# A change to a kernel

A Trainium2 kernel in raw Bass. Each change is traced through the code before it is run; then its result is given, and at the end why.

## The inputs

The reference program's inputs, by name, type and shape:

~~~text
L0_attn_a_x: float32 [1, 2048, 128]
L0_attn_a_Wq: float32 [128, 128]
L0_attn_a_Wk: float32 [128, 128]
L0_attn_a_Wv: float32 [128, 128]
L0_attn_a_Wo: float32 [128, 128]
L0_attn_b_qkv_w: float32 [128, 384]
L0_attn_b_qkv_b: float32 [384]
L0_attn_b_out_w: float32 [128, 128]
L0_attn_b_out_b: float32 [128]
L0_ffn_ln1_g: float32 [128]
L0_ffn_ln1_b: float32 [128]
L0_ffn_Wqkv: float32 [128, 384]
L0_ffn_bqkv: float32 [384]
L0_ffn_Wo: float32 [128, 128]
L0_ffn_bo: float32 [128]
L0_ffn_ln2_g: float32 [128]
L0_ffn_ln2_b: float32 [128]
L0_ffn_gate_w: float32 [128, 8]
L0_ffn_W1: float32 [8, 128, 512]
L0_ffn_b1: float32 [8, 512]
L0_ffn_W2: float32 [8, 512, 128]
L0_ffn_b2: float32 [8, 128]
L0_ffn_rW1: float32 [128, 512]
L0_ffn_rb1: float32 [512]
L0_ffn_rW2: float32 [512, 128]
L0_ffn_rb2: float32 [128]
L0_ffn_coef_w: float32 [128, 2]
L0_ffn_coef_b: float32 [2]
~~~

## The kernel

This version passes the check below. Parts that the changes do not touch are left out, as marked.

~~~python
from contextlib import ExitStack
import concourse.bass as bass
from concourse import mybir
from concourse.alu_op_type import AluOpType as ALU
F32, BF16 = mybir.dt.float32, mybir.dt.bfloat16
ACT = mybir.ActivationFunctionType
AX = mybir.AxisListType
P = 128
T, D, H, DH = 2048, 128, 16, 8
TILES = T // P
CHUNK = 512
CT = CHUNK // P
CHUNKS = T // CHUNK
QUAD = 4
QUADS = H // QUAD
PAIRS = H // 2
SLOT = 64
MCOL = 48
FFN, EXPERTS = 512, 8
NE = EXPERTS + 1
FC = FFN // P
SCALE = DH ** -0.5
MASKED = -1e30
UNIT = 1024
LEAD = 18
NQ = 4
Q_PARTS = (0, 0, 1, 1, 0, 2)
K_PARTS = (0, 1, 0, 1, 2, 0)
E1 = DH + 1
def attention_schedule(causal):
    keys = [CT * (b + 1) if causal else TILES for b in range(NQ)]
    start = [sum(keys[:b]) for b in range(NQ + 1)]
    steps = start[NQ]
    units = []
    for b in range(NQ):
        for tt in range(CT):
            seen = (CT * b + tt + 1) * P if causal else T
            for part in range(-(-seen // UNIT)):
                for h in range(QUAD):
                    width = min(UNIT, seen - UNIT * part)
                    units.append((b, tt, h, part, width, causal and UNIT * part + width == seen))
    assert len(units) % 2 == 0
    work = [u[4] for u in units]
    place = [sum(work[:k]) * steps // sum(work) for k in range(len(units))]
    first = [next(i for i, u in enumerate(units) if u[0] == b) for b in range(NQ)]
    last = [max(i for i, u in enumerate(units) if u[0] == b) for b in range(NQ)]
    sched = []
    for s in range(-LEAD - 2, steps):
        e = {"units": [], "jobs": [], "chain": []}
        for ahead in (0, 1):
            for k, u in enumerate(units):
                if ahead * steps + place[k] - LEAD == s:
                    e["units"].append((ahead, len(units) * ahead + k, *u))
                    if k == last[u[0]]:
                        e["chain"].append(e["units"][-1])
            for b in range(NQ):
                if s == ahead * steps + place[first[b]] - LEAD - 2:
                    e["jobs"].append(("qa", ahead, b))
                if s == ahead * steps + start[b] - 1:
                    e["jobs"].append(("qb", ahead, b))
        for b in range(NQ - 1):
            if s == start[b + 1] + 2:
                e["jobs"].append(("ctx", 0, b))
        sched.append(e)
    return keys, start, steps, len(units), sched[:LEAD + 2], sched[LEAD + 2:]
def build(nc, x, a_wq, a_wk, a_wv, a_wo, l_wqkv, l_bqkv, l_wo, l_bo, ln1_g, ln1_b, f_wqkv, f_bqkv,
          f_wo, f_bo, ln2_g, ln2_b, gate_w, w1, b1, w2, b2, rw1, rb1, rw2, rb2, coef_w, coef_b, out):
    top = ExitStack()
    def sb(name, cols, dt=F32, parts=P):
        return top.enter_context(nc.sbuf_tensor(name, [parts, cols], dt))
    def sem(name):
        return top.enter_context(nc.semaphore(name))
    made = {}
    def phase_sems(phase, names):
        if phase in made:
            with nc.Block() as block:
                @block.sync
                def _(sp):
                    for h in made[phase].values():
                        sp.sem_clear(h)
        else:
            made[phase] = {n: sem(f"{phase}_{n}") for n in names}
        return made[phase]
    X = sb("X", T)
    U = sb("U", T)
    XH = sb("XH", T)
    QT = sb("QT", TILES * H * SLOT, BF16)
    KT = sb("KT", PAIRS * T, BF16)
    V = sb("V", T)
    AR = sb("AR", 19456)
    W2S = sb("W2S", NE * FC * D)
    IDF = sb("IDF", P)
    IDB = sb("IDB", P, BF16)
    MQK = sb("MQK", P, BF16)
    MKQ = sb("MKQ", P, BF16)
    UPTO = sb("UPTO", P)
    ONES = sb("ONES", P)
    MHALF = sb("MHALF", TILES)
    AW = sb("AW", 4 * D)
    LW = sb("LW", 4 * D)
    FW = sb("FW", 4 * D)
    LB = sb("LB", 4 * D)
    FB = sb("FB", 4 * D)
    GB = sb("GB", 4)
    GC = sb("GC", EXPERTS + 2)
    GCB = sb("GCB", EXPERTS + 2)
    RANK = sb("RANK", EXPERTS)
# ... lines 108 to 110 left out
    MV = sb("MV", CT * 2)
    VE = sb("VE", CT)
    RSTD = sb("RSTD", CT)
    MX = sb("MX", NQ * CT * QUAD * 2)
    NM = sb("NM", 2 * CT * QUAD)
    RC = sb("RC", CT * QUAD)
    PS = top.enter_context(nc.psum_tensor("PS", [P, 8 * 512], F32))
    def bank(i, n=1):
        return PS[:, 512 * i:512 * (i + n)]
    def arena(at, cols, dt=F32):
        words = cols if dt == F32 else cols // 2
        v = AR[:, at:at + words]
        return v if dt == F32 else v.bitcast(dt)
    s_in, s_cst, s_wt, s_wtc = sem("inputs_loaded"), sem("constants_made"), sem("a_weights_turned"), sem("a_weights_kept")
    RAW = arena(0, 4 * D)
    B1R = arena(512, P)
    with nc.Block() as block:
        @block.sync
        def _(sp):
            n = 0
            loads = [(X[:, :].rearrange("p (t d) -> p t d", d=D), x.rearrange("b (t p) d -> p (b t) d", p=P))]
            loads += [(RAW[:, D * i:D * i + D], w) for i, w in enumerate((a_wq, a_wk, a_wv, a_wo))]
            loads += [(LW[:, 0:3 * D], l_wqkv), (LW[:, 3 * D:4 * D], l_wo), (FW[:, 0:3 * D], f_wqkv), (FW[:, 3 * D:4 * D], f_wo)]
            loads += [(LB[:, 0:3 * D], l_bqkv.partition_broadcast(P)), (LB[:, 3 * D:4 * D], l_bo.partition_broadcast(P))]
            loads += [(FB[:, 0:3 * D], f_bqkv.partition_broadcast(P)), (FB[:, 3 * D:4 * D], f_bo.partition_broadcast(P))]
            loads += [(GB[:, i:i + 1], v.rearrange("(p o) -> p o", o=1)) for i, v in enumerate((ln1_g, ln1_b, ln2_g, ln2_b))]
            loads += [(GC[:, 0:EXPERTS], gate_w), (GC[:, EXPERTS:EXPERTS + 2], coef_w),
                      (GCB[:, EXPERTS:EXPERTS + 2], coef_b.partition_broadcast(P))]
# ... lines 139 to 143 left out
            loads += [(w2v[:, EXPERTS, :, :], rw2.rearrange("(c p) d -> p c d", p=P))]
            for dst, src in loads:
                sp.dma_start(dst, src).then_inc(s_in, 16)
                n += 16
            sp.wait_ge(s_in, n)
# ... lines 149 to 171 left out
        def _(pe):
            pe.wait_ge(s_cst, 10 + EXPERTS)
            pe.wait_ge(s_in, 16 * n_loads)
            for i in range(4):
                pe.transpose(bank(0)[:, D * i:D * i + D], RAW[:, D * i:D * i + D], IDF[:, :])
            n = NE * FC
            pe.transpose(bank(1)[:, 0:n], B1R[0:n, :], IDF[0:n, 0:n]).then_inc(s_wt, 1)
        @block.scalar
        def _(act):
            act.wait_ge(s_wt, 1)
            act.copy(AW[:, :], bank(0)).then_inc(s_wtc, 1)
            act.copy(B1T[:, :], bank(1)[:, 0:NE * FC]).then_inc(s_wtc, 1)
        @block.vector
        def _(dve):
            dve.memset(QT[:, :].bitcast(F32), 0.0).then_inc(s_wtc, 1)
    def norm_dve(dve, s, c, j, n, src, dst):
        k = n * c + j
        if k:
            dve.wait_ge(s["xh"], CT * k)
        for i in range(CT):
            dve.bn_stats(ST6[:, 6 * i:6 * i + 6], src[:, bass.ds((CT * c + i) * P, P)]).then_inc(s["st"], 1)
        dve.wait_ge(s["st"], CT * k + CT)
        for i in range(CT):
# ... lines 195 to 197 left out
        for i in range(CT):
            dve.tensor_scalar(dst[:, bass.ds((CT * c + i) * P, P)], src[:, bass.ds((CT * c + i) * P, P)],
                              MV[:, 2 * i:2 * i + 1], RSTD[:, i:i + 1], ALU.subtract, ALU.mult).then_inc(s["xh"], 1)
    def norm_pool(pool, s, k):
        pool.wait_ge(s["mv"], CT * k + CT)
        if k:
            pool.wait_ge(s["xh"], CT * k)
        pool.tensor_scalar(VE[:, :], MV[:, :].rearrange("p (t two) -> p t two", two=2)[:, :, 1], 1e-5, None,
                           ALU.add).then_inc(s["ve"], 1)
        pool.wait_ge(s["ve"], k + 1)
        pool.tensor_tensor(RSTD[:, :], VE[:, :], MHALF[:, 0:CT], ALU.pow).then_inc(s["rstd"], 1)
    def prepare(kind):
        s = phase_sems("prepare", ("st", "mv", "ve", "rstd", "xh", "turned", "xt", "qkv", "qk", "v",
                                            "a0", "r1", "a1", "a2", "tok", "ktp", "kte", "e", "ones", "bias"))
        W = {"a": AW, "f": FW, "l": LW}[kind]
        B = {"a": None, "f": FB, "l": LB}[kind]
        norms = 2 if kind == "f" else 1
        KTOK = [arena(4096 * p // 2 * 1, 4096, BF16) for p in range(2)]
        QK = [arena(4096 + 1024 * p, 1024) for p in range(2)]
        R1 = [arena(6144 + 1024 * p, 1024) for p in range(2)]
        A = [[arena(8192 + 512 * (3 * p + i), 1024, BF16) for i in range(3)] for p in range(2)]
        XT = [arena(11264 + 512 * p, 512) for p in range(2)]
        TB = [bank(0), bank(1)]
        G = [bank(2, 3), bank(5, 3)]
        QF = KT[:, :].bitcast(F32)
        V1 = QT[:, :].bitcast(F32)
        with nc.Block() as block:
            @block.gpsimd
            def _(pool):
                for k in range(norms * CHUNKS):
                    norm_pool(pool, s, k)
                if kind == "f":
                    pool.wait_ge(s["xh"], CT * norms * CHUNKS)
                    pool.tensor_tensor(U[:, :].rearrange("p (t d) -> p t d", d=D), U[:, :].rearrange("p (t d) -> p t d", d=D),
# ... lines 232 to 245 left out
            def _(dve):
# ... lines 247 to 252 left out
                if kind == "l":
                    dve.memset(V1[:, 0:TILES * H * E1], 1.0).then_inc(s["ones"], 1)
                    dve.wait_ge(s["ones"], 1)
                else:
                    for p in range(2):
                        kp = KTOK[p].rearrange("p (n s) -> p n s", s=SLOT)
                        dve.memset(kp[:, :, MCOL:MCOL + 3], 1.0).then_inc(s["ones"], 1)
                        dve.memset(kp[:, :, MCOL + 3:SLOT], 0.0).then_inc(s["ones"], 1)
                for c in range(CHUNKS):
                    p = c % 2
                    src = G[p][:, 0:1024].rearrange("p (i q d) -> p i q d", i=CT, d=D)
                    dst = QK[p].rearrange("p (q i d) -> p i q d", i=CT, d=D)
                    vsrc = G[p][:, 1024:1536]
                    dve.wait_ge(s["qkv"], c + 1)
                    if kind != "l" and c >= 2:
                        dve.wait_ge(s["a0"], c - 1)
                        dve.wait_ge(s["r1"], c - 1)
                    if kind == "l":
                        vdst = V1[:, c * CT * H * E1:(c + 1) * CT * H * E1].rearrange("p (n e) -> p n e", e=E1)[:, :, 0:DH]
                    else:
                        vdst = V[:, c * CHUNK:(c + 1) * CHUNK]
                    if B is None:
                        dve.tensor_copy(dst, src).then_inc(s["qk"], 1)
                        dve.tensor_copy(vdst, vsrc).then_inc(s["v"], 1)
                    else:
                        for i in range(CT):
                            ins = dve.tensor_tensor(dst[:, i], src[:, i], B[:, 0:2 * D].rearrange("p (q d) -> p q d", d=D), ALU.add)
                        ins.then_inc(s["qk"], 1)
                        if kind == "l":
                            for i in range(CT):
                                ins = dve.tensor_tensor(vdst[:, H * i:H * i + H, :],
                                                        vsrc[:, D * i:D * i + D].rearrange("p (h d) -> p h d", d=DH),
                                                        B[:, 2 * D:3 * D].rearrange("p (h d) -> p h d", d=DH), ALU.add)
                        else:
                            ins = dve.tensor_tensor(vdst.rearrange("p (i d) -> p i d", d=D), vsrc.rearrange("p (i d) -> p i d", d=D),
                                                    B[:, 2 * D:3 * D].unsqueeze(1).to_broadcast([P, CT, D]), ALU.add)
                        ins.then_inc(s["v"], 1)
                    if kind == "l":
                        dve.wait_ge(s["qk"], c + 1)
                        dve.tensor_scalar(R1[p], QK[p], 0.0, None, ALU.min).then_inc(s["r1"], 1)
                        dve.wait_ge(s["e"], c + 1)
                        fdst = QF[:, 2 * c * CHUNK:2 * (c + 1) * CHUNK]
                        dve.scalar_tensor_tensor(out=fdst, in0=QK[p], scalar=0.0, in1=A1F[p], op0=ALU.max,
                                                 op1=ALU.add).then_inc(s["tok"], 1)
                        continue
                    qd = QT[:, c * CT * H * SLOT:(c + 1) * CT * H * SLOT].rearrange("p (n s) -> p n s", s=SLOT)
                    kd = KTOK[p].rearrange("p (n s) -> p n s", s=SLOT)
                    dve.wait_ge(s["a2"], c + 1)
                    if c >= 2:
                        dve.wait_ge(s["ktp"], CT * (c - 1))
                    for slot in range(6):
                        for half, (dd, parts) in enumerate(((qd, Q_PARTS), (kd, K_PARTS))):
                            a = A[p][parts[slot]][:, CHUNK * half:CHUNK * half + CHUNK].rearrange("p (n d) -> p n d", d=DH)
                            ins = dve.tensor_copy(dd[:, :, DH * slot:DH * slot + DH], a)
                    ins.then_inc(s["tok"], 1)
            @block.tensor
            def _(pe):
                def turn(c):
                    p = c % 2
                    pe.wait_ge(s["xh"], norms * CT * (c + 1))
                    if c >= 2:
                        pe.wait_ge(s["xt"], c - 1)
                    for i in range(CT):
                        ins = pe.transpose(TB[p][:, P * i:P * i + P], XH[:, (CT * c + i) * P:(CT * c + i + 1) * P], IDF[:, :])
                    ins.then_inc(s["turned"], 1)
                def project(c):
                    p = c % 2
                    pe.wait_ge(s["xt"], c + 1)
                    if c >= 2:
                        if kind == "l":
                            pe.wait_ge(s["v"], c - 1)
                        else:
                            pe.wait_ge(s["kte"], CT * (c - 1))
                    for i in range(CT):
# ... lines 327 to 330 left out
                def turn_k(c):
                    p = c % 2
                    pe.wait_ge(s["tok"], c + 1)
                    if c < 2:
                        pe.wait_ge(s["ones"], 4 if kind == "a" else 4)
                    for i in range(CT):
                        if i == 3:
                            pe.wait_ge(s["kte"], CT * c + 1)
                        dst = G[p][:, 512 * (i % 3):512 * (i % 3) + 512].bitcast(BF16)
                        for j in range(PAIRS):
                            ins = pe.transpose(dst[:, P * j:P * j + P],
                                               KTOK[p][:, (i * PAIRS + j) * P:(i * PAIRS + j + 1) * P], IDB[:, :])
                        ins.then_inc(s["ktp"], 1)
# ... lines 344 to 347 left out
                for c in range(CHUNKS):
                    if c + 2 < CHUNKS:
                        turn(c + 2)
                    if kind != "l":
                        turn_k(c)
                    if c + 2 < CHUNKS:
                        project(c + 2)
            @block.scalar
            def _(act):
                def take_xt(c):
                    p = c % 2
                    act.wait_ge(s["turned"], c + 1)
                    if c >= 2:
                        act.wait_ge(s["qkv"], c - 1)
                    if kind == "f":
                        ins = act.activation(XT[p], TB[p], ACT.Identity, bias=GB[:, 1:2], scale=GB[:, 0:1])
                    else:
                        ins = act.copy(XT[p], TB[p])
                    ins.then_inc(s["xt"], 1)
                take_xt(0)
                take_xt(1)
                for c in range(CHUNKS):
                    p = c % 2
                    if kind == "l":
                        act.wait_ge(s["r1"], c + 1)
                        act.activation(A1F[p], R1[p], ACT.Exp).then_inc(s["e"], 1)
# ... lines 374 to 377 left out
                    if c >= 2:
                        act.wait_ge(s["tok"], c - 1)
                    act.copy(A[p][0], QK[p]).then_inc(s["a0"], 1)
                    if c + 2 < CHUNKS:
                        take_xt(c + 2)
                    act.wait_ge(s["r1"], c + 1)
                    act.copy(A[p][1], R1[p]).then_inc(s["a1"], 1)
                    for i in range(CT):
                        act.wait_ge(s["ktp"], CT * c + i + 1)
                        tile = CT * c + i
                        src = G[p][:, 512 * (i % 3):512 * (i % 3) + 512].bitcast(BF16).rearrange("p (j t) -> p j t", t=P)
                        act.copy(KT[:, :].rearrange("p (j t) -> p j t", t=T)[:, :, P * tile:P * tile + P], src).then_inc(s["kte"], 1)
    A1F = [arena(8192 + 1024 * p, 1024) for p in range(2)]
    def attention(causal):
        s = phase_sems("attention", ("staged", "qa", "qae", "qb", "qbe", "score", "max", "part", "minus",
                                            "qk", "exp", "pv", "acc", "ctx", "ctxe", "rcp", "done", "kc", "kn", "vc", "vset", "qset"))
        keys, start, steps, per_quad, lead_in, body = attention_schedule(causal)
        block_of = [b for b in range(NQ) for _ in range(keys[b])]
        PR = [arena(2048 * i, 2048) for i in range(2)]
        QM = [arena(4096 + 512 * b, 1024, BF16) for b in range(NQ)]
        QA = [arena(6144 + 1024 * b, QUAD * CHUNK, BF16) for b in range(NQ)]
        QB = [arena(10240 + 1024 * i, QUAD * CHUNK, BF16) for i in range(2)]
        CTX = arena(12288, 512)
        CN = arena(12800, 512)
        KC = arena(13312, 2 * T, BF16)
        KN = arena(15360, 2 * T, BF16)
        VC = arena(17408, TILES * QUAD * 32)
        parts = [-(-(CT * (b + 1) * P if causal else T) // UNIT) for b in range(NQ)]
        MB = [bank(0, 2), bank(2, 2)]
        SB = [bank(4), bank(5)]
        ACC, MISC = bank(6), bank(7)
        kv = lambda k: k.rearrange("p (j t) -> p j t", t=T)
        vc = VC.rearrange("p (t h e) -> p t h e", h=QUAD, e=32)
        lead_units = sum(len(e["units"]) for e in lead_in)
        before = {k: sum(j[0] == k for e in lead_in for j in e["jobs"]) for k in ("qa", "qb", "ctx")}
        EV = {"qa": "qae", "qb": "qbe", "ctx": "ctxe"}
        primed = ("pv", "ctx", "exp", "acc", "ctxe", "done")
        def wait(e, name, n):
            n = n + 1 if name in primed else n
            if not isinstance(n, int) or n > 0:
                e.wait_ge(s[name], n)
        def pe_unit(pe, g, ahead, u, b, tt, h, part, width, diagonal, in_next):
            n = per_quad * g + u
            if not isinstance(n, int) or n >= 2:
                wait(pe, "max", n - 1)
            if tt == 0 and h == 0 and part == 0:
                wait(pe, "qae", NQ * (g + ahead) + b + 1)
                if in_next:
                    wait(pe, "kn", 16 * (g + 1))
            q = QA[b][:, CHUNK * h + P * tt:CHUNK * h + P * tt + P]
            for a in range(0, width, CHUNK):
                w = min(CHUNK, width - a)
                k = kv(KN if in_next else KC)[:, h // 2, UNIT * part + a:UNIT * part + a + w]
                dst = MB[u % 2][:, a:a + w]
                masked = diagonal and a + w == width
                ins = pe.matmul(dst, q, k, start=True, stop=not masked)
                if masked:
                    ins = pe.matmul(dst[:, w - P:w], IDB[:, :], MQK[:, :], start=False, stop=True)
            ins.then_inc(s["score"], 1)
        def pe_scores(pe, g, st, h):
            n = steps * g + st
            b = block_of[st]
            kt = st - start[b]
            lo = max(0, kt - CT * b) * P if causal else 0
            wait(pe, "exp", 4 * n + (h - 1 if st else max(h - 1, 0)))
            if kt == 0 and h == 0:
                wait(pe, "qbe", NQ * g + b + 1)
            q = QB[b % 2][:, CHUNK * h + lo:CHUNK * h + CHUNK]
            k = kv(KC)[:, h // 2, P * kt:P * kt + P]
            dst = SB[h % 2]
            diagonal = causal and kt >= CT * b
            ins = pe.matmul(dst[:, lo:CHUNK], k, q, start=True, stop=not diagonal)
            if diagonal:
                ins = pe.matmul(dst[:, lo:lo + P], IDB[:, :], MKQ[:, :], start=False, stop=True)
            ins.then_inc(s["qk"], 1)
        def pe_values(pe, g, st):
            n = steps * g + st
            b = block_of[st]
            kt = st - start[b]
            lo = max(0, kt - CT * b) * P if causal else 0
            wait(pe, "exp", 4 * n + 4)
            if kt == 0:
                wait(pe, "acc", NQ * g + b)
            if st == 0:
                wait(pe, "vc", g + 1)
            pr = PR[st % 2].rearrange("p (h t) -> p h t", t=CHUNK)
            for h in range(QUAD):
                ins = pe.matmul(ACC[32 * h:32 * h + 32, lo:CHUNK], vc[:, kt, h, :], pr[:, h, lo:CHUNK],
                                start=kt == 0, stop=kt == keys[b] - 1)
            ins.then_inc(s["pv"], 1)
        def pe_job(pe, g, kind, ahead, b, seen):
            for k in ("qa", "qb", "ctx"):
                wait(pe, EV[k], seen[k](g))
            nb = NQ * (g + ahead) + b
            if kind == "ctx":
                wait(pe, "acc", nb + 1)
                for i in range(CT):
                    ins = pe.transpose(MISC[:, P * i:P * i + P], CTX[:, P * i:P * i + P], IDF[:, :])
            else:
                pe.wait_ge(s["staged" if kind == "qa" else "minus"], nb + 1)
                q = QM[b].rearrange("p (t j r) -> p t j r", j=2, r=P)
                dst = MISC.bitcast(BF16).rearrange("p (j t) -> p j t", t=CHUNK)
                for j in range(2):
                    for i in range(CT):
                        ins = pe.transpose(dst[:, j, P * i:P * i + P], q[:, i, j, :], IDB[:, :])
            ins.then_inc(s[kind], 1)
        def seen_before(entries, base, per):
            out, n = [], dict(base)
            for e in entries:
                row = []
                for job in e["jobs"]:
                    row.append({k: (lambda g, a=n[k], m=per[k]: a + m * g) for k in n})
                    n[job[0]] += 1
                out.append(row)
            return out, n
        zero = {"qa": 0, "qb": 0, "ctx": 0}
        seen_lead, _ = seen_before(lead_in, zero, zero)
        per = {"qa": NQ, "qb": NQ, "ctx": NQ}
        seen_body, seen_end = seen_before(body, before, per)
        def in_quad(e, last):
            keep = lambda x: not (last and x[0])
            return [u for u in e["units"] if keep(u)], [j for j in e["jobs"] if not (last and j[1])]
        def pe_body(pe, g, last):
            pe.wait_ge(s["kc"], g + 1)
            for st, e in enumerate(body):
                units, jobs = in_quad(e, last)
                for k, job in enumerate(e["jobs"]):
                    if job in jobs:
                        seen = seen_body[st][k]
                        if last:
                            gone = {q: sum(j[0] == q and j[1] for ee in body[:st] for j in ee["jobs"])
                                    + sum(j[0] == q and j[1] for j in e["jobs"][:k]) for q in zero}
                            seen = {q: (lambda g, f=seen[q], m=gone[q]: f(g) - m) for q in zero}
                        pe_job(pe, g, *job, seen)
                half = (len(units) + 1) // 2
                pe_scores(pe, g, st, 0)
                pe_scores(pe, g, st, 1)
                for u in units[:half]:
                    pe_unit(pe, g, *u, in_next=u[0] == 1)
                pe_scores(pe, g, st, 2)
                pe_scores(pe, g, st, 3)
                if st:
                    pe_values(pe, g, st - 1)
                for u in units[half:]:
                    pe_unit(pe, g, *u, in_next=u[0] == 1)
            pe_values(pe, g, steps - 1)
            seen = dict(seen_end)
            if last:
                for q in zero:
                    seen[q] -= sum(j[0] == q and j[1] for ee in body for j in ee["jobs"])
            pe_job(pe, g, "ctx", 0, NQ - 1, {q: (lambda g, a=seen[q], m=per[q]: a + m * g) for q in zero})
        def dve_unit(dve, g, ahead, u, b, tt, h, part, width, diagonal):
            wait(dve, "score", per_quad * g + u + 1)
            at = ((b * CT + tt) * QUAD + h) * 2 + part
            dve.tensor_reduce(MX[:, at:at + 1], MB[u % 2][:, 0:width], AX.X, ALU.max).then_inc(s["max"], 1)
        def dve_chain(dve, g, ahead, b, u_end):
            nb = NQ * (g + ahead) + b
            mx = MX[:, b * CT * QUAD * 2:(b + 1) * CT * QUAD * 2].rearrange("p (n c) -> p n c", c=2)
            q = QM[b].rearrange("p (n s) -> p n s", s=SLOT)
            n_part = 4 * nb
            dve.wait_ge(s["max"], u_end)
            dve.wait_ge(s["qa"], nb + 1)
            dve.tensor_reduce(NM[:, 0:16], mx[:, :, 0:parts[b]], AX.X, ALU.max,
                              negate=True).then_inc(s["part"], 1)
            dve.wait_ge(s["part"], n_part + 1)
            dve.tensor_copy(q[:, :, MCOL], NM[:, 0:16]).then_inc(s["part"], 1)
            dve.wait_ge(s["part"], n_part + 2)
            dve.tensor_tensor(NM[:, 16:32], NM[:, 0:16], q[:, :, MCOL], ALU.subtract).then_inc(s["part"], 1)
            dve.wait_ge(s["part"], n_part + 3)
            dve.tensor_copy(q[:, :, MCOL + 1], NM[:, 16:32]).then_inc(s["part"], 1)
            dve.wait_ge(s["part"], n_part + 4)
            dve.tensor_tensor(q[:, :, MCOL + 2], NM[:, 16:32], q[:, :, MCOL + 1], ALU.subtract).then_inc(s["minus"], 1)
        def dve_sums(dve, g, b):
            nb = NQ * g + b
            wait(dve, "ctxe", nb + 1)
            wait(dve, "done", nb)
            cn = CN.rearrange("p (n e) -> p n e", e=32)
            dve.reciprocal(RC[:, :], cn[:, :, DH]).then_inc(s["rcp"], 1)
        def dve_copy_k(dve, g):
            dve.wait_ge(s["kn"], 16 * (g + 1))
            wait(dve, "qk", 4 * steps * (g + 1))
            dve.tensor_copy(KC, KN).then_inc(s["kc"], 1)
        def dve_copy_v(dve, g):
            if not isinstance(g, int) or g >= 0:
                wait(dve, "pv", steps * (g + 1))
            v = V[:, :].rearrange("p (t d) -> p t d", d=D)
            q = (g + 1) * QUAD * DH
            v = v[:, :, bass.ds(q, QUAD * DH)] if not isinstance(q, int) else v[:, :, q:q + QUAD * DH]
            dve.tensor_copy(vc[:, :, :, 0:DH], v.rearrange("p t (h d) -> p t h d", d=DH)).then_inc(s["vc"], 1)
        def dve_body(dve, g, last):
            for st, e in enumerate(body):
                units, _ = in_quad(e, last)
                for u in units:
                    dve_unit(dve, g, *u)
                    if u in e["chain"]:
                        dve_chain(dve, g, u[0], u[2], per_quad * g + u[1] + 1)
                for b in range(NQ - 1):
                    if st == start[b + 1] + 3:
                        dve_sums(dve, g, b)
            if not last:
                dve_copy_k(dve, g)
                dve_copy_v(dve, g)
            dve_sums(dve, g, NQ - 1)
        def act_exp(act, g, st, h):
            n = steps * g + st
            b = block_of[st]
            lo = max(0, st - start[b] - CT * b) * P if causal else 0
            wait(act, "qk", 4 * n + h + 1)
            if h == 0:
                wait(act, "pv", steps * g + max(st - 1, 0))
            dst = PR[st % 2].rearrange("p (h t) -> p h t", t=CHUNK)[:, h, lo:CHUNK]
            act.activation(dst, SB[h % 2][:, lo:CHUNK], ACT.Exp, scale=SCALE).then_inc(s["exp"], 1)
        def act_sums(act, g, b):
            nb = NQ * g + b
            wait(act, "pv", steps * g + start[b + 1])
            wait(act, "ctx", nb)
            act.copy(CTX, ACC).then_inc(s["acc"], 1)
        def act_job(act, g, kind, ahead, b):
            nb = NQ * (g + ahead) + b
            wait(act, kind, nb + 1)
            if kind == "ctx":
                wait(act, "done", nb)
                act.copy(CN, MISC).then_inc(s["ctxe"], 1)
            else:
                src = MISC.bitcast(BF16).rearrange("p (j t) -> p j t", t=CHUNK)
                dst = (QA[b] if kind == "qa" else QB[b % 2]).rearrange("p (j i t) -> p j i t", i=2, t=CHUNK)
                act.copy(dst[0:SLOT, :, 0, :], src[0:SLOT])
                act.copy(dst[SLOT:P, :, 1, :], src[SLOT:P]).then_inc(s[EV[kind]], 1)
        def act_body(act, g, last):
            for st, e in enumerate(body):
                for job in in_quad(e, last)[1]:
                    act_job(act, g, *job)
                for h in range(QUAD):
                    act_exp(act, g, st, h)
                if st in start[1:NQ]:
                    act_sums(act, g, start.index(st) - 1)
            act_sums(act, g, NQ - 1)
            act_job(act, g, "ctx", 0, NQ - 1)
        def pool_stage(pool, g, b):
            nb = NQ * g + b
            wait(pool, "qb", nb - NQ + 1) if not isinstance(nb, int) or nb >= NQ else None
            q = QT[:, :].rearrange("p (t r) -> p t r", r=H * SLOT)
            at = g * QUAD * SLOT
            sl = slice(at, at + QUAD * SLOT) if isinstance(at, int) else bass.ds(at, QUAD * SLOT)
            pool.tensor_copy(QM[b].rearrange("p (t r) -> p t r", r=QUAD * SLOT), q[:, CT * b:CT * b + CT, sl]).then_inc(s["staged"], 1)
        def pool_context(pool, g, b):
            pool.wait_ge(s["rcp"], NQ * g + b + 1)
            cn = CN.rearrange("p (t h e) -> p t h e", h=QUAD, e=32)[:, :, :, 0:DH]
            at = g * QUAD * DH
            sl = slice(at, at + QUAD * DH) if isinstance(at, int) else bass.ds(at, QUAD * DH)
            dst = XH[:, :].rearrange("p (t d) -> p t d", d=D)[:, CT * b:CT * b + CT, sl].rearrange("p t (h d) -> p t h d", d=DH)
            rc = RC[:, :].rearrange("p (t h) -> p t h", h=QUAD).unsqueeze(3).to_broadcast([P, CT, QUAD, DH])
            pool.tensor_tensor(dst, cn, rc, ALU.mult).then_inc(s["done"], 1)
        with nc.Block() as block:
            @block.sync
            def _(sp):
                sp.dma_start(kv(KN), kv(KT[:, :])[:, 2:4, :]).then_inc(s["kn"], 16)
                with sp.Fori(0, QUADS - 2) as g:
                    sp.wait_ge(s["kc"], g + 2)
                    sp.wait_ge(s["score"], per_quad * (g + 1) + lead_units)
                    sp.dma_start(kv(KN), kv(KT[:, :])[:, bass.ds(2 * g + 4, 2), :]).then_inc(s["kn"], 16)
            @block.gpsimd
            def _(pool):
                pool.sem_inc(s["done"], 1)
                for b in range(NQ):
                    pool_stage(pool, 0, b)
                with pool.Fori(0, QUADS - 1) as g:
                    for b in range(NQ):
                        pool_stage(pool, g + 1, b)
                        pool_context(pool, g, b)
                for b in range(NQ):
                    pool_context(pool, QUADS - 1, b)
            @block.vector
            def _(dve):
                dve.tensor_copy(kv(KC), kv(KT[:, :])[:, 0:2, :]).then_inc(s["kc"], 1)
                for i, q in enumerate((*QA, *QB)):
                    qp = q.bitcast(F32).rearrange("p (j i t) -> p j i t", i=2, t=CHUNK // 2)
                    dve.memset(qp[0:SLOT, :, 1, :], 0.0)
                    dve.memset(qp[SLOT:P, :, 0, :], 0.0).then_inc(s["qset"], 1)
                dve.memset(VC, 0.0).then_inc(s["vset"], 1)
                dve.wait_ge(s["vset"], 1)
                dve.memset(vc[:, :, :, DH:DH + 1], 1.0).then_inc(s["vset"], 1)
                dve_copy_v(dve, -1)
                for e in lead_in:
                    for u in e["units"]:
                        dve_unit(dve, 0, *u)
                        if u in e["chain"]:
# ... lines 665 to 669 left out
            def _(act):
                for name in ("exp", "acc", "ctxe"):
                    act.sem_inc(s[name], 1)
                for e in lead_in:
                    for job in e["jobs"]:
                        act_job(act, 0, *job)
                with act.Fori(0, QUADS - 1) as g:
                    act_body(act, g, False)
                act_body(act, QUADS - 1, True)
            @block.tensor
            def _(pe):
                for name in ("pv", "ctx"):
                    pe.sem_inc(s[name], 1)
                pe.wait_ge(s["kc"], 1)
                pe.wait_ge(s["qset"], NQ + 2)
                for st, e in enumerate(lead_in):
                    for k, job in enumerate(e["jobs"]):
                        pe_job(pe, 0, *job, seen_lead[st][k])
                    for u in e["units"]:
                        pe_unit(pe, 0, *u, in_next=False)
                pe.wait_ge(s["vset"], 2)
                with pe.Fori(0, QUADS - 1) as g:
                    pe_body(pe, g, False)
                pe_body(pe, QUADS - 1, True)
    def project_out(W, dst_of, res):
        s = phase_sems("project", ("t", "te", "o", "oe"))
        CTT = [arena(512 * p, 512) for p in range(2)]
        with nc.Block() as block:
            @block.tensor
            def _(pe):
                def turn(c):
                    if c >= 2:
                        pe.wait_ge(s["te"], c - 1)
                    for i in range(CT):
                        ins = pe.transpose(bank(c % 2)[:, P * i:P * i + P], XH[:, (CT * c + i) * P:(CT * c + i + 1) * P], IDF[:, :])
                    ins.then_inc(s["t"], 1)
# ... lines 706 to 716 left out
            def _(act):
                for c in range(CHUNKS):
                    act.wait_ge(s["t"], c + 1)
                    if c >= 2:
                        act.wait_ge(s["o"], c - 1)
                    act.copy(CTT[c % 2], bank(c % 2)).then_inc(s["te"], 1)
            @block.vector
            def _(dve):
                for c in range(CHUNKS):
                    dve.wait_ge(s["o"], c + 1)
                    a = slice(CHUNK * c, CHUNK * c + CHUNK)
                    dve.tensor_tensor(dst_of[:, a], bank(2 + c % 2), res[:, a], ALU.add).then_inc(s["oe"], 1)
    def experts():
# ... lines 730 to 733 left out
        XTT = KT[:, :].bitcast(F32)[:, 0:T]
        HT = [KT[:, :].bitcast(F32)[:, T + 2048 * i:T + 2048 * (i + 1)] for i in range(2)]
        L = arena(512, TILES * 10)
        EX = arena(768, TILES * 10)
        G1 = arena(1024, TILES * 8)
        R = arena(1280, 16 * TILES)
        SW = arena(2048, TILES * NE)
        SWT = arena(2304, T)
        def w1(e, f):
            if e == EXPERTS:
                return W1R[:, P * f:P * f + P]
            return W1S[:, FFN * e + P * f:FFN * e + P * f + P]
        def v3(a, n):
            return a.rearrange("p (t n) -> p t n", n=n)
        def col(a):
            return a.unsqueeze(2)
        with nc.Block() as block:
            @block.sync
            def _(sp):
                sp.dma_start(W1S.rearrange("p (e f) -> p e f", f=FFN)[:, 0:EXPERTS, :], w1_in.rearrange("e p f -> p e f")).then_inc(s["w"], 16)
                sp.dma_start(W1R, rw1).then_inc(s["w"], 16)
            @block.gpsimd
            def _(pool):
                for c in range(CHUNKS):
                    norm_pool(pool, s, c)
                pool.tensor_tensor(X[:, :], X[:, :], U[:, :], ALU.add).then_inc(s["xx"], 1)
# ... lines 760 to 764 left out
                def then(ins):
                    n[0] += 1
                    ins.then_inc(s["r"], 1)
                    dve.wait_ge(s["r"], n[0])
# ... lines 769 to 806 left out
            def _(act):
# ... lines 808 to 814 left out
                for c in range(CHUNKS):
                    act.wait_ge(s["stt"], c + 1)
                    act.copy(SWT[0:NE, CHUNK * c:CHUNK * c + CHUNK], bank(2 + c % 2)[0:NE, :]).then_inc(s["sts"], 1)
                with act.Fori(0, CHUNKS) as c:
                    for e in range(NE):
# ... lines 820 to 826 left out
            def _(pe):
# ... lines 828 to 857 left out
                def second(c, e):
                    k = NE * c + e
                    pe.wait_ge(s["gelu"], 1 + FC * k + FC)
                    pe.wait_ge(s["acc"], CHUNKS + NE * c + max(e - 1, 0))
                    for i in range(CT):
                        for f in range(FC):
                            ins = pe.matmul(bank(6 + e % 2)[:, P * i:P * i + P], HT[e % 2][:, CHUNK * f + P * i:CHUNK * f + P * i + P],
                                            W2S[:, (FC * e + f) * D:(FC * e + f + 1) * D], start=f == 0, stop=f == FC - 1)
                    ins.then_inc(s["y"], 1)
                with pe.Fori(0, CHUNKS) as c:
                    for e in range(NE):
                        k = NE * c + e
                        for f in range(FC):
                            if e == 0:
                                pe.wait_ge(s["gelu"], 1 + FC * k)
                            else:
                                pe.wait_ge(s["gelu"], 1 + FC * (k - 1) + f + 1)
                            pe.matmul(bank(2 + f), w1(e, f), XTT[:, bass.ds(CHUNK * c, CHUNK)], start=True, stop=True).then_inc(s["h"], 1)
                        if e:
                            second(c, e - 1)
                    second(c, NE - 1)
    w1_in = w1
    def linear_attention():
        s = phase_sems("linear", ("kv", "ks", "c", "prod", "red", "eps", "rcp", "o"))
        N = H * E1 * DH
        QF = KT[:, :].bitcast(F32).rearrange("p (c q i d) -> p c q i d", q=2, i=CT, d=D)
        V1 = QT[:, :].bitcast(F32)[:, 0:TILES * H * E1]
        KV = [arena(1280 * i, N) for i in range(2)]
        KS = [arena(2560 + 1280 * i, N) for i in range(2)]
        PROD = arena(5120, N)
        RED = arena(6400, H * E1)
        DEN = arena(6656, H)
        RDEN = arena(6688, H)
        C = [PS[:, 2048 * i:2048 * i + N] for i in range(2)]
        def hed(a):
            return a.rearrange("p (h e d) -> p h e d", e=E1, d=DH)
        with nc.Block() as block:
# ... lines 895 to 911 left out
            def _(pe):
                for t in range(TILES):
                    i = t % 2
                    pe.wait_ge(s["kv"], t + 1)
                    pe.wait_ge(s["ks"], t + 1)
                    if t >= 2:
                        pe.wait_ge(s["prod"], t - 1)
                    for a in range(0, N, 512):
                        b = min(a + 512, N)
                        pe.matmul(C[i][:, a:b], UPTO[:, :], KV[i][:, a:b], start=True, stop=False)
                        ins = pe.matmul(C[i][:, a:b], ONES[:, :], KS[i][:, a:b], start=False, stop=True)
                    ins.then_inc(s["c"], 1)
            @block.vector
            def _(dve):
                for t in range(TILES):
# ... lines 927 to 933 left out
                    red = RED.rearrange("p (h e) -> p h e", e=E1)
                    dve.tensor_scalar(DEN, red[:, :, DH], 1e-6, None, ALU.add).then_inc(s["eps"], 1)
                    dve.wait_ge(s["eps"], t + 1)
                    dve.reciprocal(RDEN, DEN).then_inc(s["rcp"], 1)
# ... lines 938 to 940 left out
    def ffn():
        prepare("f")
        attention(False)
        project_out(FW[:, 3 * D:4 * D], U, U)
        experts()
    def restore_padding(tag):
        done = sem(tag)
        with nc.Block() as block:
            @block.vector
            def _(dve):
                dve.memset(QT[:, :].bitcast(F32), 0.0).then_inc(done, 1)
# ... lines 952 to 963 left out
        def _(sp):
            sp.dma_start(out.rearrange("b (t p) d -> p (b t) d", p=P), X[:, :].rearrange("p (t d) -> p t d", d=D)).then_inc(s_out, 16)
            sp.wait_ge(s_out, 16)
    top.close()
_INS = ["L0_attn_a_x", "L0_attn_a_Wq", "L0_attn_a_Wk", "L0_attn_a_Wv", "L0_attn_a_Wo", "L0_attn_b_qkv_w",
# ... lines 969 to 972 left out
def kernel(**inputs):
# ... lines 974 to 979 left out
    for name in _INS:
        a = _np.ascontiguousarray(inputs[name])
        arrays[f"in_{name}_dram"] = a
        args.append(nc.dram_tensor(f"in_{name}_dram", a.shape, _mybir.dt.from_np(a.dtype), kind="ExternalInput").ap())
    args.append(nc.dram_tensor("out_dram", (1, T, D), F32, kind="ExternalOutput").ap())
# ... lines 985 to 988 left out
~~~

## The check

Each version is built for the chip and then run in the instruction-level simulator with its race detector on. The run must end, and the outputs must be finite and agree with the reference within bounds. A version can fail by a data race, a semaphore race, a deadlock, NaN or inf, wrong values, a read of memory that it has not written, or a refusal by the build. The simulator fills memory that was never written with NaN and refuses most reads of bytes that still belong to an earlier tile.

## Change 1, to the kernel above

~~~diff
--- before.py
+++ after.py
@@ -22,7 +22,7 @@
 SCALE = DH ** -0.5
 MASKED = -1e30
 UNIT = 1024
-LEAD = 18
+LEAD = 21
 NQ = 4
 Q_PARTS = (0, 0, 1, 1, 0, 2)
 K_PARTS = (0, 1, 0, 1, 2, 0)
@@ -45,7 +45,8 @@
     first = [next(i for i, u in enumerate(units) if u[0] == b) for b in range(NQ)]
     last = [max(i for i, u in enumerate(units) if u[0] == b) for b in range(NQ)]
     sched = []
-    for s in range(-LEAD - 2, steps):
+    early = 6 if causal else 5
+    for s in range(-LEAD - early, steps):
         e = {"units": [], "jobs": [], "chain": []}
         for ahead in (0, 1):
             for k, u in enumerate(units):
@@ -54,15 +55,15 @@
                     if k == last[u[0]]:
                         e["chain"].append(e["units"][-1])
             for b in range(NQ):
-                if s == ahead * steps + place[first[b]] - LEAD - 2:
+                if s == ahead * steps + place[first[b]] - LEAD - early:
                     e["jobs"].append(("qa", ahead, b))
-                if s == ahead * steps + start[b] - 1:
+                if s == ahead * steps + start[b] - (2 if causal else 4):
                     e["jobs"].append(("qb", ahead, b))
         for b in range(NQ - 1):
             if s == start[b + 1] + 2:
                 e["jobs"].append(("ctx", 0, b))
         sched.append(e)
-    return keys, start, steps, len(units), sched[:LEAD + 2], sched[LEAD + 2:]
+    return keys, start, steps, len(units), sched[:LEAD + early], sched[LEAD + early:]
 def build(nc, x, a_wq, a_wk, a_wv, a_wo, l_wqkv, l_bqkv, l_wo, l_bo, ln1_g, ln1_b, f_wqkv, f_bqkv,
           f_wo, f_bo, ln2_g, ln2_b, gate_w, w1, b1, w2, b2, rw1, rb1, rw2, rb2, coef_w, coef_b, out):
     top = ExitStack()
@@ -416,16 +417,16 @@
             n = n + 1 if name in primed else n
             if not isinstance(n, int) or n > 0:
                 e.wait_ge(s[name], n)
-        def pe_unit(pe, g, ahead, u, b, tt, h, part, width, diagonal, in_next):
+        def pe_unit(pe, g, ahead, u, b, tt, h, part, width, diagonal, in_next, only=None):
             n = per_quad * g + u
-            if not isinstance(n, int) or n >= 2:
+            if not only and (not isinstance(n, int) or n >= 2):
                 wait(pe, "max", n - 1)
-            if tt == 0 and h == 0 and part == 0:
+            if not only and tt == 0 and h == 0 and part == 0:
                 wait(pe, "qae", NQ * (g + ahead) + b + 1)
                 if in_next:
                     wait(pe, "kn", 16 * (g + 1))
             q = QA[b][:, CHUNK * h + P * tt:CHUNK * h + P * tt + P]
-            for a in range(0, width, CHUNK):
+            for a in range(0, width, CHUNK) if only is None else (CHUNK * only,):
                 w = min(CHUNK, width - a)
                 k = kv(KN if in_next else KC)[:, h // 2, UNIT * part + a:UNIT * part + a + w]
                 dst = MB[u % 2][:, a:a + w]
@@ -433,7 +434,8 @@
                 ins = pe.matmul(dst, q, k, start=True, stop=not masked)
                 if masked:
                     ins = pe.matmul(dst[:, w - P:w], IDB[:, :], MQK[:, :], start=False, stop=True)
-            ins.then_inc(s["score"], 1)
+            if a + w == width:
+                ins.then_inc(s["score"], 1)
         def pe_scores(pe, g, st, h):
             n = steps * g + st
             b = block_of[st]
@@ -497,7 +499,11 @@
         def in_quad(e, last):
             keep = lambda x: not (last and x[0])
             return [u for u in e["units"] if keep(u)], [j for j in e["jobs"] if not (last and j[1])]
+        def pe_products(pe, g, list_):
+            for u, i in list_:
+                pe_unit(pe, g, *u, in_next=u[0] == 1, only=i)
         def pe_body(pe, g, last):
+            kept = []
             pe.wait_ge(s["kc"], g + 1)
             for st, e in enumerate(body):
                 units, jobs = in_quad(e, last)
@@ -509,17 +515,18 @@
                                     + sum(j[0] == q and j[1] for j in e["jobs"][:k]) for q in zero}
                             seen = {q: (lambda g, f=seen[q], m=gone[q]: f(g) - m) for q in zero}
                         pe_job(pe, g, *job, seen)
-                half = (len(units) + 1) // 2
+                fresh = [(u, i) for u in units for i in range(-(-u[6] // CHUNK))]
+                n = len(fresh) // 4
                 pe_scores(pe, g, st, 0)
+                pe_products(pe, g, kept)
                 pe_scores(pe, g, st, 1)
-                for u in units[:half]:
-                    pe_unit(pe, g, *u, in_next=u[0] == 1)
-                pe_scores(pe, g, st, 2)
-                pe_scores(pe, g, st, 3)
                 if st:
                     pe_values(pe, g, st - 1)
-                for u in units[half:]:
-                    pe_unit(pe, g, *u, in_next=u[0] == 1)
+                pe_scores(pe, g, st, 2)
+                pe_products(pe, g, fresh[:n])
+                pe_scores(pe, g, st, 3)
+                kept = fresh[len(fresh) - n:] if st + 1 < steps else []
+                pe_products(pe, g, fresh[n:len(fresh) - len(kept)])
             pe_values(pe, g, steps - 1)
             seen = dict(seen_end)
             if last:
@@ -592,25 +599,37 @@
             wait(act, "pv", steps * g + start[b + 1])
             wait(act, "ctx", nb)
             act.copy(CTX, ACC).then_inc(s["acc"], 1)
-        def act_job(act, g, kind, ahead, b):
+        def act_job(act, g, kind, ahead, b, pieces=range(4)):
             nb = NQ * (g + ahead) + b
-            wait(act, kind, nb + 1)
+            if 0 in pieces:
+                wait(act, kind, nb + 1)
             if kind == "ctx":
                 wait(act, "done", nb)
                 act.copy(CN, MISC).then_inc(s["ctxe"], 1)
-            else:
-                src = MISC.bitcast(BF16).rearrange("p (j t) -> p j t", t=CHUNK)
-                dst = (QA[b] if kind == "qa" else QB[b % 2]).rearrange("p (j i t) -> p j i t", i=2, t=CHUNK)
-                act.copy(dst[0:SLOT, :, 0, :], src[0:SLOT])
-                act.copy(dst[SLOT:P, :, 1, :], src[SLOT:P]).then_inc(s[EV[kind]], 1)
+                return
+            src = MISC.bitcast(BF16).rearrange("p (j t) -> p j t", t=CHUNK)
+            dst = (QA[b] if kind == "qa" else QB[b % 2]).rearrange("p (j i t) -> p j i t", i=2, t=CHUNK)
+            for k in pieces:
+                j, half = divmod(k, 2)
+                r = slice(SLOT * half, SLOT * half + SLOT)
+                ins = act.copy(dst[r, j, half, :], src[r, j])
+            if 3 in pieces:
+                ins.then_inc(s[EV[kind]], 1)
+        readout = {}
+        for st, e in enumerate(body):
+            for job in e["jobs"]:
+                for k in range(1 if job[0] == "ctx" else 4):
+                    at = (st + k // 2, 2 * (k % 2)) if causal else (st + k, 0)
+                    readout.setdefault(at, []).append((job, range(4) if job[0] == "ctx" else [k]))
         def act_body(act, g, last):
-            for st, e in enumerate(body):
-                for job in in_quad(e, last)[1]:
-                    act_job(act, g, *job)
+            for st in range(steps):
+                if st - 1 in start[1:NQ]:
+                    act_sums(act, g, start.index(st - 1) - 1)
                 for h in range(QUAD):
+                    for job, pieces in readout.get((st, h), []):
+                        if not (last and job[1]):
+                            act_job(act, g, *job, pieces)
                     act_exp(act, g, st, h)
-                if st in start[1:NQ]:
-                    act_sums(act, g, start.index(st) - 1)
             act_sums(act, g, NQ - 1)
             act_job(act, g, "ctx", 0, NQ - 1)
         def pool_stage(pool, g, b):
~~~

### Trace

1. Hunks in order.
- `LEAD` goes from 18 to 21: units move three steps earlier.
- `early` is 6 (causal) or 5: length of the lead-in.
- "qa" moves to `place[first[b]] - LEAD - early`; "qb" moves to `start[b] - 2` (causal) or `- 4`. Touches `MISC` (bank 7), `QA`, `QB`, `qae`, `qbe`.
- The lead-in/body split moves to `LEAD + early`.
- `pe_unit` gains `only`: one 512-column piece of `MB` per call; waits on `max`, `qae`, `kn`.
- `score` is incremented only when `a + w == width`.
- `pe_products` and `kept` are new.
- `pe_body` spreads pieces among the scores; `pe_values(st - 1)` moves ahead of score 2 (`ACC`, `PR`, `exp`, `acc`, `pv`).
- `act_job` splits into four copies out of `MISC`; the job wait goes with piece 0, the increment with piece 3.
- `readout` places the pieces; `act_sums` moves to the head of step `start + 1`.

2. `only`. For `only=0`, `not only` is true, so the first piece carries the `max`, `qae` and `kn` waits. For `only=1` there are none, but it follows piece 0 on PE. The order `kept`, `fresh[:n]`, `fresh[n:len - len(kept)]` keeps pieces in sequence. With `n = 0`, `fresh[len(fresh):]` is empty. At `st + 1 == steps`, `kept` is `[]`, so every piece is issued once. A 1024-wide unit increments `score` at `a = 512`, a 640-wide one at `a = 512, w = 128`. One increment per unit remains.

3. The four copies. `dst[r, j, half, :]` against `src[r, j]`, with `r` equal to 0:64 or 64:128, gives 64 by 512 bf16 on both sides. ScalarE reads PSUM and writes SBUF, which is legal. The union of the four equals the two old copies. The other halves come from the `qset` memsets, awaited by `pe.wait_ge(s["qset"], NQ + 2)`.

4. Non-causal schedule. `start = 0,16,32,48,64`, 128 units, `place[k] = k // 2`. Block b's units run at steps 16b−21 to 16b−6. Body jobs: qa at 6, 22, 38, 54, read out over four steps (6 to 9, and so on); qb at 12, 28, 44, 60 (12 to 15, last 60 to 63); ctx at 18, 34, 50. Does any `pe_job` wait for a readout that lies in its own step or later? After qa 6 (ends 9) comes qb 12; after qb 12 (ends 15) comes ctx 18; after ctx 18 comes qa 22. Every gap is three steps or more, so no cycle forms.

5. Non-causal, remaining waits. The first unit of block 2 is at step 11 and needs `qae` from step 9. qb at 12 needs `minus` for block 1; its last unit is at step 10, with the kept piece issued in step 11. `QB[1]` written at 12 to 15 was last read by block 3 of the previous quad, and ACT's own `qk` waits in `act_exp` lie between. `wait(pe, "qbe", ...)` at step 16 follows piece 3 at (15, 0). These close.

6. `act_sums` and `pe_values`. With `start[1] = 16`: ACT at the head of step 17 waits `pv` for 16 real steps; `pe_values(15)` is issued in PE step 16 after score 1 and needs only the exps of step 15. `pe_values(16)` in step 17 has `kt == 0` and waits `acc` for that copy, so `ACC` is not overwritten early. Scores 0 and 1 of step 17 need 4·17−1 and 4·17 exps, all in step 16. `act_exp` at `h == 0` waits `pv` through step `st - 2`, issued in step `st - 1`, which guards `PR[st % 2]`.

7. Causal schedule. `keys = 4,8,12,16`, `start = 0,4,12,24,40`, `steps = 40`. Work per block is 5120, 13312, 21504, 29696, total 69632. `place[first] = 0, 2, 10, 22`. qa with `ahead = 0` falls at −27, −25, −17, −5, all in the lead-in, so `before["qa"] = 4`. With `ahead = 1` it falls at 13, 15, 23, 35. qb falls at −2, then 2, 10, 22, and 38 for the next quad. ctx falls at `start[b + 1] + 2` = 6, 14, 26.

8. Causal steps 0 to 13, g = 0. qb(1) at 2 is read out at (2,0), (2,2), (3,0), (3,2); the score at step 4 then finds `qbe` at 2. `act_sums(0)` at step 5 feeds ctx at 6. qb(2) at 10 needs `minus` 3, from the chain of block 2 at step 22 − 21 = 1; its readout ends at (11,2), ahead of step 12. qa at 13 needs `staged` 5, from `pool_stage(pool, 1, 0)`, which waits only `qb` 1. All of these are met, and the machine reaches step 14.

9. Causal step 14. `at = (st + k // 2, 2 * (k % 2))` puts the pieces of `("qa", 1, 0)` at (13,0), (13,2), (14,0), (14,2). The increment is under `if 3 in pieces`, so `qae` reaches 5 only at (14,2). On PE, step 14 opens with the job `("ctx", 0, 1)`, ahead of `pe_scores(pe, g, 14, 0)`. Its first lines are `for k in ("qa", "qb", "ctx"): wait(pe, EV[k], seen[k](g))`. `seen["qa"](0)` is 4 plus the one job at step 13, so PE waits for `qae >= 5`; `qae` is not in `primed`. The `gone` correction applies only when `last` is true, and g = 0 runs with `last` false.

10. ACT in step 14. `readout[(14, 0)]` holds piece 2 of the qa job, then the ctx job with `range(4)`. That call runs `wait(act, "ctx", nb + 1)` with `nb = 1`, primed to 3: the prime, ctx(0) and ctx(1). ctx(1) is incremented by the transposes that PE issues only after `qae >= 5`. Piece 3 lies behind this wait in ACT's program, and also behind `act_exp(14, 0)`, which needs `qk` from a score that PE has not issued. No other instruction increments `qae`. PE waits on ACT and ACT on PE, whatever the timing.

11. Remaining places. The same shape recurs at step 23: qb(3) at 22 increments `qbe` at (23,2), while `("qa", 1, 2)` opens PE step 23 waiting for it. `KN` is still guarded by `sp.wait_ge(s["score"], per_quad * (g + 1) + lead_units)`, with `lead_units` recomputed from the new lead-in. No buffer grows.

12. The lines that call `attention(True)` (952 to 963) are left out; only `attention(False)` in `ffn` is printed. The causal branch, `MQK` and `MKQ` are printed, and the finding holds wherever that branch is run.

13. Weighing. The non-causal path closes in steps 4 to 6, and the causal path shows no unordered access before step 14. The cycle of steps 9 and 10 is certain on every schedule, in the first trip of the `Fori` loop; the one at step 23 comes later and is never reached. The forecast is a deadlock in the causal attention, PE held at `qae >= 5` and ScalarE at `ctx >= 3`.

Verdict before the run: it deadlocks (chance of passing: 3 in 100).

### Result

The version deadlocked.

~~~text
DeadlockException: Deadlock detected!
simulate(): machine quiescent with 6 timeline(s) still parked — deadlock:
  Core 0: PE waits for ACT, ACT waits for PE.
  The program has branches, so an instruction said to be still to come may never run.
  Core 0: PE is stuck at I-3770 (EventSemaphore, just before kernel.py:477): attention_qae (Sem126) is 4 and must be >= 5. ACT I-1921 (TensorCopy, kernel.py:615) would add 1, but comes 7 instructions after I-1906, where ACT is stuck; 19 more instructions would add to it.
  Core 0: ACT is stuck at I-1906 (EventSemaphore, just before kernel.py:608): attention_ctx (Sem137) is 2 and must be >= 3. PE I-3435 (Matmult, kernel.py:477) adds 1 on each pass of its loop, and PE is stuck in that loop at I-3770; 25 more instructions would add to it.
  Core 0: DVE is stuck at I-1057 (TensorReduce, kernel.py:539): attention_score (Sem129) is 87 and must be >= 88. PE I-3201 (Matmult, kernel.py:434) adds 1 on each pass of its loop, and PE is stuck in that loop at I-3770; 644 more instructions would add to it.
  Core 0: SP is stuck at I-24410 (FusedRegOps, just before kernel.py:657): attention_kc (Sem141) is 1 and must be >= 2. DVE I-1411 (TensorCopy, kernel.py:566) would add 1, but comes 171 instructions after I-1057, where DVE is stuck; 4 more instructions would add to it.
  Core 0: PL is stuck at I-24417 (FusedRegOps, just before kernel.py:649): attention_rcp (Sem139) is 1 and must be >= 2. DVE I-1009 (Reciprocal, kernel.py:562) adds 1 on each pass of its loop, and DVE is stuck in that loop at I-1057; 23 more instructions would add to it.
~~~

## Trying a fix

Steps 9 and 10 found it: PE's `attention_qae` 4 against 5 and ACT's `attention_ctx` 2 against 3 are that cycle. A repair must finish each causal readout before the next step's job; placing its four pieces in one step also cures step 23.

~~~diff
--- before.py
+++ after.py
@@ -620,5 +620,5 @@
             for job in e["jobs"]:
                 for k in range(1 if job[0] == "ctx" else 4):
-                    at = (st + k // 2, 2 * (k % 2)) if causal else (st + k, 0)
+                    at = (st, k) if causal else (st + k, 0)
                     readout.setdefault(at, []).append((job, range(4) if job[0] == "ctx" else [k]))
         def act_body(act, g, last):
~~~

Piece 3 now comes before `act_exp(13, 3)`, and the exponentials ahead of it need only scores that PE issues in step 13. So `qae` reaches 5 before the ctx job at step 14, and `qbe` likewise before step 23. Every piece still follows its wait and no count changes. The main risk is a fault later in the causal body, or in the non-causal pass, that this deadlock hid; the printed waits there appear to close. Chance of passing: 88 in 100.

The patched version passed the check.

The patch cures the fault: the run passed, not run on a chip, with QA and QB readouts still in four pieces; their spread over two causal steps is given up.

Only the jobs at steps 13 and 22 were four-piece readouts followed by a job one step later, so the patch gives up the spread also where no job follows in the next step. "need only scores" is false: `act_exp(13, 0)` also waits for `pv`, supplied by `pe_values(11)` in PE step 12.

## Why change 1 failed

The rule comes from the code: `pe_job` opens with `wait(pe, EV[k], seen[k](g))`, so no job starts until every earlier job is read out of `MISC`. The same wait loop stands in the original kernel, where both copies were issued at the head of the job's own step.

A chip would likely hang too (not run): the Trainium skill, Debugging Trainium Hangs, names unsatisfiable semaphore waits as a cause of hangs.

The trace in hindsight. Steps 9 and 10 decided it, with the right cause and both awaited semaphore values.

Step 1 calls `early` the "length of the lead-in", which is false: the lead-in is `sched[:LEAD + early]`, 27 steps in the causal branch and 26 in the other.

Step 4, "Every gap is three steps or more", is false: qb 60 ends at (63, 0) and the closing ctx job follows step 63 directly. No cycle results, since that piece precedes `act_exp` of step 63.

Step 10, "No other instruction increments `qae`", is false as worded: the message counts 19 more. All come from `act_job` on the stuck ScalarE.

Step 12 left open whether the causal branch is run, since its call is in left-out lines; the values 4 and 2 settle that it runs. Step 11's second cycle was never reached (not run); in the patched version the qb readout ends at (22, 3), before the qa job of step 23, so it does not have that cycle.

To carry over. When a readout is split into pieces spread over later steps, or jobs are moved in a schedule, list the step of every job and of the piece that carries its increment, for each branch of the schedule. Check that, for every job that waits for that increment, the piece does not lie behind a wait that only this job or a later instruction of its engine can satisfy, directly or through another engine.
